# A change to a kernel

A Trainium2 kernel in raw Bass. Each change is traced through the code before it is run; then its result is given, and at the end why.

## The inputs

The reference program's inputs, by name, type and shape:

~~~text
x: float32 [1250, 512]
src: int32 [41250]
dst: int32 [41250]
edge_attr_8: float32 [41250, 8]
L0_gnn_ln_g: float32 [512]
L0_gnn_ln_b: float32 [512]
L0_gnn_Wq: float32 [512, 512]
L0_gnn_bq: float32 [512]
L0_gnn_Wk: float32 [512, 512]
L0_gnn_bk: float32 [512]
L0_gnn_Wv: float32 [512, 512]
L0_gnn_bv: float32 [512]
L0_gnn_W1: float32 [512, 512]
L0_gnn_b1: float32 [512]
L0_gnn_W2: float32 [512, 512]
L0_gnn_b2: float32 [512]
L0_mix_Wq: float32 [512, 512]
L0_mix_bq: float32 [512]
L0_mix_Wk: float32 [512, 512]
L0_mix_bk: float32 [512]
L0_mix_Wv: float32 [512, 512]
L0_mix_bv: float32 [512]
L0_mix_Wp: float32 [512, 512]
L0_mix_bp: float32 [512]
~~~

## The kernel

This version passes the check below. Parts that the changes do not touch are left out, as marked.

~~~python
import concourse.bass as bass
from concourse import mybir
from contextlib import ExitStack
F32 = mybir.dt.float32
BF16 = mybir.dt.bfloat16
I32 = mybir.dt.int32
U32 = mybir.dt.uint32
ALU = mybir.AluOpType
ACT = mybir.ActivationFunctionType
AX = mybir.AxisListType
N, D, H = 1250, 512, 8
HD = D // H
E = 41250
P = 128
NT = 10
NP = NT * P
LAST = N - (NT - 1) * P
KC = D // P
PIECES = ((0, 4), (4, 4), (8, 2))
HV = HD + 1
SCALE = HD ** -0.5
# ... lines 22 to 30 left out
X = 110
COLS = N + X
CELLS = NP * COLS
# ... lines 34 to 40 left out
PARTS = tuple(-(-(b - a) // 57) for a, b in zip((0,) + EDGE, EDGE))
# ... lines 42 to 53 left out
def blocks(g):
    d0, n = GROUPS[g]
    return ((0, P, 8), (P, LAST, 9), (N - d0, X, None)) if g == 2 else tuple((i * P, P, d0 // P + i) for i in range(4))
# ... lines 57 to 62 left out
        self.eng, self.sem, self.n = eng, sem, 0
    def inc(self, instruction):
        instruction.then_inc(self.sem, 1)
        self.n += 1
    def link(self, instruction):
        self.inc(instruction)
        self.eng.wait_ge(self.sem, self.n)
TAU = [("x", 0, k) for k in range(KC)]
for _j, (_t0, _n) in enumerate(PIECES):
    if _j < 2:
        TAU += [("x", _j + 1, k) for k in range(KC)]
    TAU += [("k", _t0 + i) for i in range(_n)]
TAU_OF = {what: i for i, what in enumerate(TAU)}
PROJ = []
for _j, (_t0, _n) in enumerate(PIECES):
    PROJ += [("q", _j, m) for m in range(KC)] + [("k", _j, m) for m in range(KC)] + [("v", _t0 + i) for i in range(_n)]
for _j, (_t0, _n) in enumerate(PIECES):
# ... lines 80 to 86 stand in the diff
    PROJ += [("my", _t)] + ([("zs", _t + 2)] if _t + 2 < NT else [])
PROJ_OF = {what: i for i, what in enumerate(PROJ)}
def gps_layer(nc, x, src, dst, w_edge, ln_g, ln_b, Wq, bq, Wk, bk, Wv, bv, W1, b1, W2, b2,
              mWq, mbq, mWk, mbk, mWv, mbv, mWp, mbp, out):
    ctx = ExitStack()
    with ctx:
        ctx.enter_context(nc.allow_non_contiguous_dma(reason="columns of biases; rows of edges"))
        def sb(name, shape, dt=F32):
            return ctx.enter_context(nc.sbuf_tensor(name, shape, dt))
        def sem(name):
            return ctx.enter_context(nc.semaphore(name))
        def dram(name, shape):
            return nc.dram_tensor(name, shape, F32).ap()
        w_tab = dram("w_tab", [CELLS, H])
        kv_rows = dram("kv_rows", [N, 2 * D])
        q_rows = dram("q_rows", [NP, D])
        state = dram("state", [NP, SW])
        XRES = sb("XRES", [P, NT, D])
        KT = sb("KT", [P, KC, N])
        QT = sb("QT", [P, KC, NP])
        V = sb("V", [P, NT, D])
        QMN = sb("QMN", [P, KC * NP])
# ... lines 109 to 112 left out
        AR = sb("AR", [P, 21568])
        ident = sb("ident", [P, P])
# ... lines 115 to 121 left out
        bias_row = [sb(f"bias_row{i}", [P, D]) for i in range(3)]
        cols = sb("cols", [P, 6, KC])
        qbias = sb("qbias", [P, KC])
        kbias = sb("kbias", [P, KC])
        mqneg = sb("mqneg", [P, KC])
        eps_c = sb("eps_c", [P, 1])
        MV = sb("MV", [P, NT, 2])
        stat = sb("stat", [P, 6])
        sq = sb("sq", [P, 2, NT])
        r1 = sb("r1", [P, NT])
        r2 = sb("r2", [P, NT])
        v2 = sb("v2", [P, NT])
        shift = sb("shift", [P, NT])
        gain = sb("gain", [P, NT])
        viol = sb("viol", [QL, 12])
        flag = sb("flag", [1, 1], I32)
        top = sb("top", [QL, 2, SLOTS])
        e_idx = sb("e_idx", [QL, SLOTS], U32)
        w_idx = sb("w_idx", [QL, SLOTS], U32)
        wx = sb("wx", [QL, SLOTS, H])
        xd = sb("xd", [X, NT], U32)
        MX = [sb(f"MX{g}", [P, NT, H]) for g in range(3)]
# ... lines 144 to 149 stand in the diff
        lstat = sb("lstat", [P, 6])
        lmv = sb("lmv", [P, NT, 2])
        lr = sb("lr", [P, 4, NT])
        idle = sb("idle", [1, 2])
        def ar(a, n, parts=P):
            return AR[0:parts, a:a + n]
        slot = [ar(2048 * i, 2048).rearrange("p (k n) -> p k n", k=KC) for i in range(4)]
        xnT = ar(8192, 5120).rearrange("p (k n) -> p k n", k=KC)
        x2T = [ar(13312 + 2048 * i, 2048).rearrange("p (k n) -> p k n", k=KC) for i in range(2)]
# ... lines 159 to 164 stand in the diff
        eK = ar(20488, 512)
        eQ = [ar(17408 + 1024 * i, 512) for i in range(2)]
        rQ = [ar(17920 + 1024 * i, 512) for i in range(2)]
        KVW = ar(8192, 2048).rearrange("p (k n) -> p k n", k=KC)
        W1T = ar(10240, 2048).rearrange("p (k n) -> p k n", k=KC)
        sWq, sWk, sWv, sMq = slot
        sMk, sMv, sMp, sW1 = slot[0], slot[1], slot[2], slot[3]
        sW2 = ar(14856, 2048).rearrange("p (k n) -> p k n", k=KC)
# ... lines 173 to 180 stand in the diff
        steps1250 = ar(20874, 330)
        lists = ar(21204, 10 * SLOTS, QL).rearrange("p (i s) -> p i s", s=SLOTS)
        QM = QMN[:, :].rearrange("p (k n) -> p k n", k=KC)
        num = QMN[:, :].rearrange("p (t d) -> p t d", t=NT)
        key = QMN[0:QL, 0:NCH * WIN].rearrange("p (k w) -> p k w", w=WIN)
        r2B = QMN[:, 1760:3040]
        same = QMN[0:QL, 3040:3520].bitcast(BF16).rearrange("p (j h) -> p j h", j=CJ)
        loser = QMN[0:QL, 3520:3850].rearrange("p (k j) -> p k j", k=NCH)
        e1 = QMN[0:QL, 4000:4330]
        e2 = QMN[0:QL, 4330:4660]
        zeq = QMN[0:QL, 4330:4660].rearrange("p (k j) -> p k j", k=NCH)
        cell = QMN[0:QL, 4660:4990].rearrange("p (k j) -> p k j", k=NCH)
        oneslot = QMN[0:QL, 0:SLOTS * X].rearrange("p (s x) -> p s x", s=SLOTS)
        oc1 = QMN[0:QL, 4000:4160].rearrange("p (c s) -> p c s", c=NT)
        cum = QMN[0:QL, 4160:4320].rearrange("p (c s) -> p c s", c=NT)
        slm = QMN[0:QL, 4320:4480].rearrange("p (c s) -> p c s", c=NT)
# ... lines 197 to 206 left out
        ws = [[ar(8192 + 1024 * i + 512 * hh, 512) for hh in range(2)] for i in range(2)] + [[bias_row[1 + hh][:, :] for hh in range(2)]]
# ... lines 208 to 235 left out
        bank = [ctx.enter_context(nc.psum_tensor(f"bank{i}", [P, 512], F32)) for i in range(8)]
# ... lines 237 to 245 left out
        s_cols = sem("columns_ready")
        s_row = sem("rows_loaded")
        s_w4 = [sem(f"weights_loaded{i}") for i in range(4)]
# ... lines 249 to 265 left out
        s_chk = sem("weights_to_check_loaded")
        s_kvx = [sem(f"loser_rows_loaded{i}") for i in range(3)]
        s_d, s_a, s_p = sem("dve_chain"), sem("act_chain"), sem("pool_chain")
        s_mvr = sem("moments_ready")
        s_sq1 = sem("root1_ready")
        s_v2 = sem("var2_ready")
        s_sq2 = sem("root2_ready")
        s_r2 = sem("gain2_ready")
        s_r2p = sem("gain2_spread")
        s_r2b = sem("gain2_row_ready")
        s_xn = sem("normed")
        s_res = sem("residual_ready")
        s_tt = sem("transposed")
        s_ta = sem("transposes_taken")
        s_td = sem("inputs2_ready")
# ... lines 281 to 286 stand in the diff
        s_vst = sem("v_rows_stored")
        s_mqn = sem("mix_q_min")
        s_mqe = sem("mix_q_parts")
        s_qm = sem("mix_q_ready")
        s_mkn = sem("mix_k_min")
        s_mke = sem("mix_k_exp")
        s_km = sem("mix_k_ready")
        s_kv = sem("mix_kv_summed")
        s_kve = sem("mix_kv_ready")
        s_z = sem("mix_z_ready")
        s_zb = sem("mix_z_copied")
        s_wl = [sem(f"tile_loaded{i}") for i in range(2)]
        s_pen = sem("mask_ready")
        s_s = sem("scores_ready")
        s_ttr = sem("weighted_ready")
# ... lines 302 to 353 left out
        def taken(eng, what):
            r = PROJ_OF[what]
            eng.wait_ge(s_pf[r % 4], r // 4 + 1)
        @block.sync
        def _(sp):
# ... lines 359 to 368 left out
            def empty(k):
# ... lines 370 to 375 left out
                parts = PARTS[k]
                for i in range(parts):
                    b, m = a * H + n // parts * i, n // parts
                    sp.dma_start(tabz[:, :, b:b + m], ztile[:, 0:m].unsqueeze(1).to_broadcast([P, NT, m])).then_inc(s_empty[k % 4], 16)
# ... lines 380 to 383 left out
            sp.dma_start(sWk, wv(Wk)).then_inc(s_w4[1], 16)
# ... lines 385 to 397 left out
            def load_tile(w):
# ... lines 399 to 404 left out
                if w == 0:
                    sp.wait_ge(s_pr, PROJ_OF["kvw", KC - 1] + 1)
# ... lines 407 to 426 left out
        def _(pool):
            pool.memset(ztile[:, :], EMPTY).then_inc(s_zt, 1)
            pool.memset(ident[:, :], 0.0).then_inc(s_const, 1)
# ... lines 430 to 434 left out
            pool.affine_select(out=ident[:, :], in_=ident[:, :], compare_op=ALU.not_equal, fill=1.0,
# ... lines 436 to 467 left out
            def general():
                pool.wait_ge(s_g0, 1)
                pool.dma_start(state.rearrange("(t p) c -> p t c", p=P), g_init.unsqueeze(1).to_broadcast([P, NT, SW])).then_inc(s_gw, 16)
# ... lines 471 to 484 left out
                with pool.Fori(0, GT) as i:
# ... lines 486 to 497 left out
                    pool.indirect_dma_start(out=state, out_offset=bass.IndirectOffsetOnAxis(ap=g_wi, axis=0),
                                            in_=g_new, in_offset=None,
                                            bounds_check=NP - 1, oob_is_err=False).then_inc(s_gw, 16)
# ... lines 501 to 513 left out
            pool.wait_ge(s_pr, len(PROJ))
# ... lines 515 to 517 left out
            for c in range(NT):
                if c >= 3:
                    pool.wait_ge(s_pv, 4 * (2 * NT + c - 2))
                pool.indirect_dma_start(out=KVx[c % 3][0:X, :], out_offset=None, in_=kv_rows,
# ... lines 522 to 524 left out
        def _(act):
# ... lines 526 to 535 left out
            act.dma_start(sWq, wv(Wq)).then_inc(s_w4[0], 16)
# ... lines 537 to 550 left out
            def gain_row(j):
                t0, n = PIECES[j]
                act.wait_ge(s_r2p, j + 1)
                act.activation(r2B[:, t0 * P:(t0 + n) * P], bank[6][:, 0:n * P], ACT.Copy).then_inc(s_r2b, 1)
            def take_x(j):
                t0, n = PIECES[j]
                for k in range(KC):
                    tau = TAU_OF["x", j, k]
                    act.wait_ge(s_tt, tau + 1)
                    act.activation(xnT[:, k, t0 * P:(t0 + n) * P], bank[tau % 2][:, 0:n * P], ACT.Copy).then_inc(s_ta, 1)
            def take_q(j):
                t0, n = PIECES[j]
                for m in range(KC):
                    r = PROJ_OF["q", j, m]
                    act.wait_ge(s_pr, r + 1)
                    if j == 0 and m == 0:
                        act.wait_ge(s_be, 1)
                    act.activation(QT[:, m, t0 * P:(t0 + n) * P], bank[2 + r % 4][:, 0:n * P], ACT.Identity,
                                   bias=qbias[:, m:m + 1], scale=SCALE).then_inc(s_pf[r % 4], 1)
            def k_rows(t):
                tau = TAU_OF["k", t]
                r = rows_of(t)
                act.wait_ge(s_tt, tau + 1)
                if t >= 2:
                    act.wait_ge(s_kvst[t % 2], 16 * (t // 2))
                act.activation(stg[t % 2][0:r, :], bank[tau % 2][0:r, :], ACT.Copy).then_inc(s_ta, 1)
                act.wait_ge(s_ta, tau + 1)
                act.dma_start(kv_rows[t * P:t * P + r, 0:D], stg[t % 2][0:r, :]).then_inc(s_kvst[t % 2], 16)
# ... lines 579 to 584 stand in the diff
            roots(1)
            for i, a in enumerate((bv, mbk, mbv)):
                act.dma_start(bias_row[i][:, :], a.partition_broadcast(P)).then_inc(s_row, 16)
            load_x(2)
            act.dma_start(sMq, wv(mWq)).then_inc(s_w4[3], 16)
            residual(0)
            for j in range(3):
                take_q(j)
                if j < 2:
                    gain_row(j + 1)
                    take_x(j + 1)
                if j == 0:
                    roots(2)
                if j < 2:
                    residual(j + 1)
                t0, n = PIECES[j]
                for t in range(t0, t0 + n):
                    k_rows(t)
            act.wait_ge(s_pr, PROJ_OF["mq", 0, 0])
# ... lines 604 to 606 left out
            act.mul(mqneg[:, :], cols[:, 4, :], -1.0).then_inc(s_a, 1)
            act.wait_ge(s_a, 1)
            def mix_q(j):
                t0, n = PIECES[j]
                for m in range(KC):
                    r = PROJ_OF["mq", j, m]
                    i = j * KC + m
                    act.wait_ge(s_pr, r + 1)
# ... lines 615 to 617 left out
                    act.activation(rQ[i % 2][:, 0:n * P], bank[2 + r % 4][:, 0:n * P], ACT.Relu, bias=cols[:, 4, m:m + 1]).then_inc(s_pf[r % 4], 1)
                    act.wait_ge(s_mqn, i + 1)
                    act.activation(eQ[i % 2][:, 0:n * P], eQ[i % 2][:, 0:n * P], ACT.Exp, scale=-1.0).then_inc(s_mqe, 1)
            def mix_k(t):
                act.wait_ge(s_mkn, t + 1)
                act.activation(eK, eK, ACT.Exp).then_inc(s_mke, 1)
            act.wait_ge(s_pr, PROJ_OF["v", NT - 1] + 1)
            act.dma_start(sW2, wv(W2)).then_inc(s_w2_l, 16)
            taken(act, ("v", NT - 1))
            act.dma_start(bias_row[0][:, :], b2.partition_broadcast(P)).then_inc(s_b2_l, 16)
            for j, (t0, n) in enumerate(PIECES):
                mix_q(j)
                if j == 2:
                    act.wait_ge(s_pr, PROJ_OF["mq", 2, KC - 1] + 1)
                    act.dma_start(sW1, wv(W1)).then_inc(s_w1_l, 16)
                for t in range(t0, t0 + n):
# ... lines 634 to 639 stand in the diff
                act.activation(W1T[:, m, :], bank[2 + r % 4][:, :], ACT.Copy).then_inc(s_pf[r % 4], 1)
# ... lines 641 to 647 stand in the diff
            def copy_z(t):
                act.wait_ge(s_z, 1)
                if t >= 2:
                    act.wait_ge(s_pr, PROJ_OF["zs", t - 2] + 1)
                act.activation(zb[t % 2].rearrange("p (h d) -> p h d", h=H), zN[:, t, :].unsqueeze(2).to_broadcast([P, H, HD]), ACT.Copy).then_inc(s_zb, 1)
            for what, to in (("w12", W12), ("kvw", KVW)):
                for m in range(KC):
                    r = PROJ_OF[what, m]
                    act.wait_ge(s_pr, r + 1)
                    act.activation(to[:, m, :], bank[2 + r % 4][:, :], ACT.Copy).then_inc(s_pf[r % 4], 1)
                if what == "w12":
                    copy_z(0)
                    copy_z(1)
            for t in range(2, NT):
                copy_z(t)
            def general():
# ... lines 664 to 666 left out
                for c in range(NT):
                    act.wait_ge(s_gp, NT + 3 * GT + 2 * c + 1)
                    act.activation(g_q, bank[0][:, :], ACT.Copy).then_inc(s_ga, 1)
# ... lines 670 to 680 left out
            def even_probs(u):
# ... lines 682 to 686 left out
                act.activation(PT[u % 2][0][:, 0:nb * P], bank[2][:, 0:nb * P], ACT.Copy).then_inc(s_ea, 1)
                if on_act(u):
                    act.wait_ge(s_t, 2 * u + 2)
                    act.activation(PT[u % 2][1][:, 0:nb * P], bank[3][:, 0:nb * P], ACT.Copy).then_inc(s_ed, 1)
            def keep(w):
                act.wait_ge(s_pv, 4 * w + 4)
                act.activation(num[:, w, :], bank[4 + w % 2][:, :], ACT.Copy).then_inc(s_vfa, 1)
            def change(w):
# ... lines 695 to 697 left out
                act.activation(fo.rearrange("p (h d) -> p h d", h=H), df[:, w % 2, :].unsqueeze(2).to_broadcast([P, H, HD]), ACT.Exp).then_inc(s_fo, 1)
            def inverse(c):
# ... lines 700 to 702 left out
                act.activation(tb.rearrange("p (h d) -> p h d", h=H), rd[:, c % 2, :].unsqueeze(2).to_broadcast([P, H, HD]), ACT.Copy).then_inc(s_rb, 1)
            def loser_k(c):
                act.wait_ge(s_kxp, c + 1)
                act.activation(KTx[c % 2][:, :, :].rearrange("p k n -> p (k n)"), bank[7][:, 0:KC * X], ACT.Copy).then_inc(s_kxe, 1)
# ... lines 707 to 710 left out
            def normed(b):
                act.wait_ge(s_lg, b + 1)
                for c in range(FIN[b][0], FIN[b][0] + FIN[b][1]):
                    act.activation(XRES[:, c, :], XRES[:, c, :], ACT.Identity, bias=lr[:, 3, c:c + 1], scale=lr[:, 2, c:c + 1]).then_inc(s_o, 1)
            for u in range(NU + 8):
# ... lines 716 to 732 left out
                if p == 3 and w == NW - 1 or p == 1 and w == NW + 1:
                    normed(w // NW)
        @block.tensor
        def _(pe):
            mm = nc.tensor.matmul
            def spread(j):
# ... lines 739 to 742 left out
                for i in range(n):
                    last = nc.tensor.transpose(bank[6][:, i * P:(i + 1) * P], r2[:, t0 + i:t0 + i + 1].to_broadcast([P, P]), ident[:, :])
                last.then_inc(s_r2p, 1)
            def take(tau):
                if tau >= 2:
                    pe.wait_ge(s_ta, tau - 1)
            def transpose_x(j):
                t0, n = PIECES[j]
                pe.wait_ge(s_xn, t0 + n)
                for k in range(KC):
                    tau = TAU_OF["x", j, k]
                    take(tau)
                    for i in range(n):
                        last = nc.tensor.transpose(bank[tau % 2][:, i * P:(i + 1) * P], ta[:, i, k * P:(k + 1) * P], ident[:, :])
                    last.then_inc(s_tt, 1)
            def proj(what):
                r = PROJ_OF[what]
# ... lines 760 to 779 stand in the diff
                for m in range(KC):
                    b = proj((what, j, m))
                    for k in range(KC):
                        last = mm(b[:, 0:n], w[:, k, m * P:(m + 1) * P], src_t(k), start=(k == 0), stop=(k == KC - 1))
                    last.then_inc(s_pr, 1)
            def row_proj(what, t, w, src_t):
                b = proj((what, t))
                for k in range(KC):
                    last = mm(b[:, :], src_t(k), w[:, k, :], start=(k == 0), stop=(k == KC - 1))
                last.then_inc(s_pr, 1)
            def k_rows(t):
                tau = TAU_OF["k", t]
                r = rows_of(t)
                take(tau)
                for k in range(KC):
                    last = nc.tensor.transpose(bank[tau % 2][0:r, k * P:(k + 1) * P], KT[:, k, t * P:t * P + r], ident[:, :])
                last.then_inc(s_tt, 1)
# ... lines 797 to 816 stand in the diff
                    taken(pe, ("k", j, m))
                for i in range(n):
                    k_rows(t0 + i)
            def loser_bases():
                pe.wait_ge(s_tot, 1)
                mm(bank[7][0:QL, 0:NT], tri[:, :], tot, start=True, stop=True)
                mm(bank[7][:, 16:16 + NT], ones[:, :], tot, start=True, stop=True).then_inc(s_base, 1)
            def loser_columns():
                pe.wait_ge(s_hot, 1)
                for s in range(SLOTS):
                    last = mm(bank[7][0:X, 32:32 + NT], oneslot[:, s, :], dmx[:, :, s], start=(s == 0), stop=(s == SLOTS - 1))
                last.then_inc(s_xdp, 1)
                pe.wait_ge(s_viol, 1)
                pe.wait_ge(s_xd, 1)
                mm(bank[7][0:1, 64:65], viol[:, 0:1], ones[:, 0:1], start=True, stop=True).then_inc(s_flagp, 1)
            pe.wait_ge(s_w4[3], 16)
            def kv_sum(t):
                r = rows_of(t)
                taken(pe, ("mv", t))
# ... lines 836 to 839 left out
                for k in range(KC):
                    last = mm(bank[6 + k // 2][:, (k % 2) * 2 * HV:(k % 2 + 1) * 2 * HV], KM[t % 2][0:r, k * P:(k + 1) * P],
                              VM[t % 2][0:r, 2 * k:2 * k + 2, :], start=(t == 0 and k % 2 == 0), stop=(t == NT - 1 and k % 2 == 1))
                last.then_inc(s_kv, 1)
            for j, (t0, n) in enumerate(PIECES):
                if j == 0:
                    pe.wait_ge(s_ta, len(TAU))
                qk("mq", j, sMq, lambda k: xnT[:, k, t0 * P:(t0 + n) * P])
                if j == 0:
                    pe.wait_ge(s_mk_l, 16)
                    pe.wait_ge(s_mv_l, 16)
                for t in range(t0, t0 + n):
                    if t == 0:
                        loser_bases()
                    row_proj("mk", t, sMk, lambda k: xnT[:, k, t * P:(t + 1) * P])
                    row_proj("mv", t, sMv, lambda k: xnT[:, k, t * P:(t + 1) * P])
                    if t == 0:
                        loser_columns()
                    if t:
# ... lines 859 to 880 stand in the diff
                last = nc.tensor.transpose(b[:, k * P:(k + 1) * P], kvBD[:, k, :], ident[:, :])
            last.then_inc(s_pr, 1)
            for m in range(KC):
                b = proj(("w12", m))
                for k in range(KC):
                    if m == 0:
                        taken(pe, ("w1t", k))
                    last = mm(b[:, :], W1T[:, k, m * P:(m + 1) * P], sW2[:, k, :], start=(k == 0), stop=(k == KC - 1))
                last.then_inc(s_pr, 1)
                if m == 1:
                    b = proj(("zt",))
# ... lines 892 to 898 stand in the diff
            for k in range(KC):
                b = proj(("kvw", k))
                mm(b[:, :], kvT[:, k, :], sMp[:, k, :], start=True, stop=True).then_inc(s_pr, 1)
            def scale_q(t):
                b = proj(("zs", t))
                pe.wait_ge(s_zb, t + 1)
                for k in range(KC):
                    last = nc.tensor.transpose(b[:, k * P:(k + 1) * P], zb[t % 2][:, k * P:(k + 1) * P], ident[:, :])
                last.then_inc(s_pr, 1)
            scale_q(0)
            scale_q(1)
            for k in range(KC):
                taken(pe, ("kvw", k))
            for t in range(NT):
                taken(pe, ("zs", t))
                row_proj("my", t, KVW, lambda k: QM[:, k, t * P:(t + 1) * P])
                if t + 2 < NT:
                    scale_q(t + 2)
            for i in range(4):
                pe.wait_ge(s_pf[i], (len(PROJ) + 3 - i) // 4)
            def general():
                for c in range(NT):
                    if c:
                        pe.wait_ge(s_g0, c + 1)
                    for k in range(KC):
                        last = nc.tensor.transpose(bank[0][:, k * P:(k + 1) * P], QT[:, k, c * P:(c + 1) * P], ident[:, :])
                    last.then_inc(s_gp, 1)
                pe.wait_ge(s_g0, NT + 1)
                with pe.Fori(0, GT) as i:
                    pe.wait_ge(s_g1, i + 1)
                    mm(bank[0][0:QL, 0:QL], g_of.to_broadcast([QL, QL]), ident[0:QL, 0:QL], start=True, stop=True).then_inc(s_gp, 1)
                    pe.wait_ge(s_g2, i + 1)
                    for h in range(H):
                        last = mm(bank[1 + h // 4][0:QL, (h % 4) * QL:(h % 4 + 1) * QL], g_ws[:, h:h + 1].to_broadcast([QL, QL]), ident[0:QL, 0:QL], start=True, stop=True)
                    last.then_inc(s_gp, 1)
                    pe.wait_ge(s_g4, i + 1)
                    mm(bank[3][0:QL, :], g_eq, g_r[:, H:H + D], start=True, stop=True)
                    mm(bank[4][0:QL, 0:H], g_eq, g_r[:, 0:H], start=True, stop=True).then_inc(s_gp, 1)
                for c in range(NT):
# ... lines 938 to 940 left out
                    for k in range(KC):
                        last = nc.tensor.transpose(bank[0][:, k * P:(k + 1) * P], g_prod[:, k * P:(k + 1) * P], ident[:, :])
# ... lines 943 to 946 left out
                    for k in range(KC):
                        last = mm(bank[1][:, :], g_q[:, k * P:(k + 1) * P], W12[:, k, :], start=(k == 0), stop=(k == KC - 1))
# ... lines 949 to 953 left out
            def scores(u):
# ... lines 955 to 966 left out
                for hh in range(2):
                    mm(bs[hh][:, 0:m], qs[hh], KT[64 * hh:64 * hh + 64, p, d0:d0 + m], start=True, stop=False)
                if g == 2:
                    for hh in range(2):
                        mm(bs[hh][:, m:n], qs[hh], KTx[c % 2][64 * hh:64 * hh + 64, p, :], start=False, stop=False)
                for hh in range(2):
                    mm(bs[hh][:, 0:n], identb[:, :], pen[w % 2][:, 0:n], start=False, stop=True).then_inc(s_s, 1)
            def transposes(u):
                g = u // 4 // NT
                for hh in range(2):
# ... lines 977 to 979 left out
                    for i, (a, rws, _) in enumerate(blocks(g)):
                        last = nc.tensor.transpose(bank[2 + hh][0:rws, i * P:(i + 1) * P], ws[u % 3][hh][:, a:a + rws], ident[:, :])
                    last.then_inc(s_t, 1)
            def values(u):
# ... lines 984 to 993 left out
                for i, (a, rws, t) in enumerate(bl):
                    for hh in range(2):
                        h = 2 * p + hh
                        v = V[0:rws, t, h * HD:(h + 1) * HD] if t is not None else KVx[c % 3][0:rws, D + h * HD:D + (h + 1) * HD]
                        last = mm(bank[4 + w % 2][64 * hh:64 * hh + 64, p * P:(p + 1) * P], v, PT[u % 2][hh][0:rws, i * P:(i + 1) * P],
                                  start=(i == 0), stop=(i == len(bl) - 1))
                last.then_inc(s_pv, 1)
            def turn(f, done):
                for p in range(KC):
                    last = nc.tensor.transpose(bank[7][:, p * P:(p + 1) * P], f[:, p * P:(p + 1) * P], ident[:, :])
                last.then_inc(done, 1)
            def factor(w):
                if 2 * NT - 2 <= w < NW - 2:
                    pe.wait_ge(s_kxe, w - 2 * NT + 3)
                elif w >= NW - 2:
                    pe.wait_ge(s_yd, w - 2 * NT)
                elif w > NT:
# ... lines 1011 to 1017 left out
            def ffn(c):
                pe.wait_ge(s_tb, c + 1)
                for k in range(KC):
                    last = mm(bank[7][:, :], tb[:, k * P:(k + 1) * P], W12[:, k, :], start=(k == 0), stop=(k == KC - 1))
                last.then_inc(s_y, 1)
            def loser_k(c):
# ... lines 1024 to 1027 left out
                for k in range(KC):
                    last = nc.tensor.transpose(bank[7][:, k * X:(k + 1) * X], KVx[c % 3][0:X, k * P:(k + 1) * P], ident[0:X, 0:X])
# ... lines 1030 to 1047 left out
        def _(dve):
# ... lines 1049 to 1064 left out
            def detect(k):
                span = view(key, key.offset + k * WIN + 1, (key.ap[0], (1, CJ), (1, HALO - 1)))
                ch.link(v.tensor_tensor(same, span, key[:, k, HALO:WIN].unsqueeze(2).to_broadcast([QL, CJ, HALO - 1]), ALU.is_equal))
                ch.link(v.tensor_reduce(loser[:, k, :], same, AX.X, ALU.max))
                ch.link(v.scalar_tensor_tensor(out=loser[:, k, :], in0=dc[:, k, :], scalar=float(AHEAD[k]), in1=loser[:, k, :], op0=ALU.is_ge, op1=ALU.max))
                v.scalar_tensor_tensor(out=idx[0:QL, k, :], in0=loser[:, k, :], scalar=FAR, in1=cell[:, k, :], op0=ALU.mult, op1=ALU.add).then_inc(s_idx, 1)
            def order_checks():
                ch.link(v.tensor_tensor(dtmp, dwin[:, :, HALO:WIN], dwin[:, :, HALO - 1:WIN - 1], ALU.is_lt))
                ch.link(v.tensor_reduce(viol[:, 1:2], dtmp, AX.XY, ALU.max))
                ch.link(v.tensor_tensor(dtmp, dwin[:, :, HALO:WIN], dwin[:, :, 0:CJ], ALU.is_equal))
                ch.link(v.tensor_reduce(viol[:, 2:3], dtmp, AX.XY, ALU.max))
            def marker_check():
                dve.wait_ge(s_chk, 16)
                ch.link(v.tensor_scalar(zeq[:, :, :].rearrange("p k j -> p (k j)"), wchk[:, :, 0], EMPTY, None, ALU.is_equal))
                ch.link(v.tensor_reduce(viol[:, 6:7], zeq, AX.XY, ALU.max))
            def place_checks():
                ch.link(v.tensor_tensor(dtmp, dc[:, :, :], limits[0:QL, :].unsqueeze(2).to_broadcast([QL, NCH, CJ]), ALU.is_ge))
                ch.link(v.tensor_reduce(viol[:, 3:4], dtmp, AX.XY, ALU.max))
                for i in range(2):
                    ch.link(v.tensor_reduce(viol[:, 4 + i:5 + i], dc[:, READY[i]:NCH, :], AX.XY, ALU.min))
# ... lines 1085 to 1102 left out
            def normed(j):
                t0, n = PIECES[j]
                if j:
                    dve.wait_ge(s_tt, TAU_OF["x", j - 1, KC - 1] + 1)
                for i in range(n):
                    t = t0 + i
                    v.tensor_scalar(ta[:, i, :], XRES[:, t, :], MV[:, t, 0:1], r1[:, t:t + 1], ALU.subtract, ALU.mult).then_inc(s_xn, 1)
                dve.wait_ge(s_sq2, j + 1)
                v.reciprocal(r2[:, t0:t0 + n], sq[:, 1, t0:t0 + n]).then_inc(s_r2, 1)
            def take_x(j):
                t0, n = PIECES[j]
                if j == 2:
                    dve.wait_ge(s_pr, PROJ_OF["v", 3] + 1)
                dve.wait_ge(s_r2b, j + 1)
                for k in range(KC):
                    tau = TAU_OF["x", j, k]
# ... lines 1119 to 1135 stand in the diff
                r = PROJ_OF["k", j, m]
                dve.wait_ge(s_pr, r + 1)
                v.tensor_scalar(KT[:, m, a:b], bank[2 + r % 4][:, 0:b - a], kbias[:, m:m + 1], None, ALU.add).then_inc(s_pf[r % 4], 1)
            def take_v(t):
                r = PROJ_OF["v", t]
                dve.wait_ge(s_pr, r + 1)
# ... lines 1142 to 1167 stand in the diff
                if t == 1:
                    normed(2)
                detect(6 + t)
            for m in range(KC):
                take_k(1, m)
                detect(10 + m)
            take_x(2)
            for t in range(4, 8):
                take_v(t)
                detect(10 + t)
            for m in range(KC):
                take_k(2, m)
                detect(18 + m)
            for t in range(8, NT):
                take_v(t)
            place_checks()
# ... lines 1184 to 1194 left out
            ch.link(v.tensor_reduce(viol[:, 7:8], flat(loser), AX.X, ALU.add))
# ... lines 1196 to 1209 left out
            ch.link(v.tensor_tensor(oc1, tc_.unsqueeze(1).to_broadcast([QL, NT, SLOTS]), iota[0:QL, 0:NT].unsqueeze(2).to_broadcast([QL, NT, SLOTS]), ALU.is_equal))
            ch.link(v.tensor_tensor(oc1, oc1, ok.unsqueeze(1).to_broadcast([QL, NT, SLOTS]), ALU.mult))
            ch.link(v.tensor_tensor_scan(flat(cum), flat(oc1), ones[:, 0:1].to_broadcast([QL, NT * SLOTS]), 0.0, ALU.add, ALU.mult))
            v.tensor_reduce(tot, oc1, AX.X, ALU.add).then_inc(s_tot, 1)
            dve.wait_ge(s_tot, 1)
            ch.link(v.tensor_tensor(adj, tot, cum[:, :, SLOTS - 1], ALU.subtract))
            ch.link(v.tensor_tensor(dmx, oc1, dl.unsqueeze(1).to_broadcast([QL, NT, SLOTS]), ALU.mult))
            dve.wait_ge(s_base, 1)
            ch.link(v.tensor_tensor(adj, bank[7][0:QL, 0:NT], adj, ALU.add))
            ch.link(v.tensor_reduce(viol[:, 8:9], bank[7][0:QL, 16:16 + NT], AX.X, ALU.max))
            ch.link(v.tensor_scalar(viol[:, 8:9], viol[:, 8:9], float(X), None, ALU.is_gt))
            ch.link(v.tensor_tensor(slm, cum, adj.unsqueeze(2).to_broadcast([QL, NT, SLOTS]), ALU.add))
            ch.link(v.tensor_tensor(slm, slm, oc1, ALU.mult))
            ch.link(v.tensor_reduce(sl, slm.rearrange("p c s -> p s c"), AX.X, ALU.add))
# ... lines 1224 to 1227 left out
            v.tensor_tensor(oneslot, sl.unsqueeze(2).to_broadcast([QL, SLOTS, X]), iota[0:QL, 0:X].unsqueeze(1).to_broadcast([QL, SLOTS, X]), ALU.is_equal).then_inc(s_hot, 1)
            v.tensor_reduce(viol[:, 0:1], viol[:, 1:9], AX.X, ALU.max).then_inc(s_viol, 1)
            dve.wait_ge(s_xdp, 1)
            v.tensor_copy(xd[:, :], bank[7][0:X, 32:32 + NT]).then_inc(s_xd, 1)
            dve.wait_ge(s_flagp, 1)
            v.tensor_copy(flag[:, :], bank[7][0:1, 64:65]).then_inc(s_flag, 1)
            def mix_q(j):
                t0, n = PIECES[j]
                for m in range(KC):
                    i = j * KC + m
                    dve.wait_ge(s_mqe, i + 1)
                    taken(dve, ("mq", j, m))
                    v.tensor_tensor(QM[:, m, t0 * P:(t0 + n) * P], eQ[i % 2][:, 0:n * P], rQ[i % 2][:, 0:n * P], ALU.add).then_inc(s_qm, 1)
            def mix_k(t):
                r = PROJ_OF["mk", t]
                dve.wait_ge(s_pr, r + 1)
                v.tensor_tensor(zK, bank[2 + r % 4][:, :], bias_row[1][:, :], ALU.add).then_inc(s_pf[r % 4], 1)
                taken(dve, ("mk", t))
                v.tensor_scalar(eK, zK, 0.0, None, ALU.min).then_inc(s_mkn, 1)
                r = PROJ_OF["mv", t]
                dve.wait_ge(s_pr, r + 1)
                if t >= 2:
                    dve.wait_ge(s_kv, t - 1)
                v.tensor_tensor(VM[t % 2][:, :, 0:HD], bank[2 + r % 4][:, :].rearrange("p (h c) -> p h c", h=H),
                                bias_row[2][:, :].rearrange("p (h c) -> p h c", h=H), ALU.add).then_inc(s_pf[r % 4], 1)
# ... lines 1253 to 1255 left out
            dve.wait_ge(s_pr, PROJ_OF["v", NT - 1] + 1)
# ... lines 1257 to 1266 left out
            ch.link(v.memset(ksE, 0.0))
            for b in range(2):
                got = bank[6 + b][:, 0:4 * HV].rearrange("p (k c) -> p k c", k=2)
                for a in range(2):
                    q = slice(64 * a, 64 * a + 64)
                    v.tensor_copy(kvBD[q, 2 * b:2 * b + 2, 64 * a:64 * a + 64], got[q, :, HV * a:HV * a + HD])
                    for k in range(2):
                        h = 4 * b + 2 * k + a
                        v.tensor_copy(ksE[q, 2 * b + k, h:h + 1], got[q, k, HV * a + HD:HV * a + HV])
            v.memset(nmx[0:1, 1, 0:1], 0.0).then_inc(s_kve, 1)
            dve.wait_ge(s_b2_l, 16)
            r = PROJ_OF["ball",]
            dve.wait_ge(s_pr, r + 1)
            v.tensor_tensor(bias_row[0][:, :], bank[2 + r % 4][:, :], bias_row[0][:, :], ALU.add).then_inc(s_pf[r % 4], 1)
            taken(dve, ("ball",))
            dve.wait_ge(s_mbp_l, 16)
            ch.link(v.tensor_tensor(bias_row[0][:, :], bias_row[0][:, :], bias_row[1][:, :], ALU.add))
            dve.wait_ge(s_res, NT)
            for t in range(NT):
                last = v.tensor_tensor(XRES[:, t, :], XRES[:, t, :], bias_row[0][:, :], ALU.add)
            ch.link(last)
            r = PROJ_OF["zt",]
            dve.wait_ge(s_pr, r + 1)
            v.reciprocal(zN.rearrange("p t h -> p (t h)"), bank[2 + r % 4][:, 0:NT * H]).then_inc(s_pf[r % 4], 1)
            taken(dve, ("zt",))
            v.memset(nmx[0:1, 0, 0:1], 0.0).then_inc(s_z, 1)
            def scale_q(t):
                r = PROJ_OF["zs", t]
                q = QM[:, :, t * P:(t + 1) * P]
                dve.wait_ge(s_pr, r + 1)
                v.tensor_tensor(q, bank[2 + r % 4][:, :].rearrange("p (k n) -> p k n", k=KC), q, ALU.mult).then_inc(s_pf[r % 4], 1)
            scale_q(0)
            scale_q(1)
            for t in range(NT):
                r = PROJ_OF["my", t]
                dve.wait_ge(s_pr, r + 1)
                v.tensor_tensor(XRES[:, t, :], bank[2 + r % 4][:, :], XRES[:, t, :], ALU.add).then_inc(s_pf[r % 4], 1)
                if t + 2 < NT:
                    scale_q(t + 2)
            def general():
                gc = Count(dve, s_gd)
                heads = lambda a: a.rearrange("p (h d) -> p h d", h=H)
                over = lambda a: a.unsqueeze(2).to_broadcast([QL, H, HD])
# ... lines 1310 to 1319 left out
                with dve.Fori(0, GT) as i:
# ... lines 1321 to 1329 left out
                    gc.link(v.tensor_reduce(g_last, g_prod[0:QL, 0:QL], AX.X, ALU.max))
# ... lines 1331 to 1333 left out
                    gc.link(v.tensor_reduce(g_sc, heads(g_prod[0:QL, :]), AX.X, ALU.add))
# ... lines 1335 to 1337 left out
                    for b in range(2):
                        gc.link(v.tensor_tensor(g_b[:, 4 * b:4 * b + 4, :], bank[1 + b][0:QL, 0:4 * QL].rearrange("p (h e) -> p h e", h=4),
                                                g_pen.unsqueeze(1).to_broadcast([QL, 4, QL]), ALU.add))
                    gc.link(v.tensor_reduce(g_tm, g_b, AX.X, ALU.max))
# ... lines 1342 to 1354 left out
                for c in range(NT):
# ... lines 1356 to 1360 left out
                    v.tensor_tensor(heads(g_prod), heads(g_st[:, 2 * H:SW]), g_rec.unsqueeze(2).to_broadcast([P, H, HD]), ALU.mult).then_inc(s_g6, 1)
# ... lines 1362 to 1403 left out
            def denominators(w):
# ... lines 1405 to 1407 left out
                before = den if g == 2 else DG[0]
                ch.link(v.tensor_tensor(den[:, c, :], before[:, c, :], fo.rearrange("p (h d) -> p h d", h=H)[:, :, 0], ALU.mult))
                ch.link(v.tensor_tensor(den[:, c, :], den[:, c, :], DG[g][:, c, :], ALU.add))
                if g == 2:
                    ch.link(v.tensor_scalar(den[:, c, :], den[:, c, :], 1e-16, None, ALU.add))
                    v.reciprocal(rd[:, w % 2, :], den[:, c, :]).then_inc(s_r, 1)
# ... lines 1414 to 1438 left out
            def digits(b):
# ... lines 1440 to 1443 left out
                mean = lambda m: lmv[:, t, 0:1].to_broadcast([P, n, m])
# ... lines 1445 to 1450 left out
                ch.link(v.tensor_tensor(y, y, lr[:, 1, t].unsqueeze(2).to_broadcast([P, n, 51]), ALU.mult))
                v.tensor_scalar(dg[:, :, 3:6], y[:, :, 48:51], 0.5, None, ALU.is_gt)
                ch.link(v.tensor_scalar(ht, y[:, :, 0:48], 0.5, None, ALU.is_gt))
                v.tensor_tensor(dg[:, :, 6:8], dg[:, :, 4:6], dg[:, :, 3:4].to_broadcast([P, n, 2]), ALU.mult)
                four = lambda a: a.rearrange("p t (a b) -> p t a b", b=16)
                ch.link(v.tensor_tensor(four(ht), four(ht), down16[:, :].unsqueeze(1).unsqueeze(1).to_broadcast([P, n, 3, 16]), ALU.mult))
                v.tensor_tensor(dg[:, :, 8:9], dg[:, :, 6:7], dg[:, :, 7:8], ALU.mult)
                ch.link(v.tensor_reduce(dg[:, :, 0:3], four(ht), AX.X, ALU.max))
# ... lines 1459 to 1475 left out
                ch.link(v.tensor_tensor(hb, iota[:, 0:16].unsqueeze(1).unsqueeze(1).to_broadcast([P, n, 2, 16]),
                                        dg[:, :, 9:11].unsqueeze(3).to_broadcast([P, n, 2, 16]), ALU.is_equal))
                ch.link(v.tensor_tensor(ht[:, :, 0:32], ht[:, :, 0:32], dg[:, :, 8:9].to_broadcast([P, n, 32]), ALU.mult))
# ... lines 1479 to 1530 left out
~~~

## The check

Each version is built for the chip and then run in the instruction-level simulator with its race detector on. The run must end, and the outputs must be finite and agree with the reference within bounds. A version can fail by a data race, a semaphore race, a deadlock, NaN or inf, wrong values, a read of memory that it has not written, or a refusal by the build. The simulator fills memory that was never written with NaN and refuses most reads of bytes that still belong to an earlier tile.

## Change 1, to the kernel above

~~~diff
--- before.py
+++ after.py
@@ -80,7 +80,7 @@
     PROJ += [("mq", _j, m) for m in range(KC)]
     for i in range(_n):
         PROJ += [("mk", _t0 + i), ("mv", _t0 + i)]
-PROJ += [("ball",)] + [("w1t", m) for m in range(KC)] + [("den", j) for j in range(3)] + [("kvt",)]
+PROJ += [("parts",)] + [("w1t", m) for m in range(KC)] + [("ball",)] + [("den", j) for j in range(3)] + [("kvt",)]
 PROJ += [("w12", 0), ("w12", 1), ("zt",), ("w12", 2), ("w12", 3)] + [("kvw", k) for k in range(KC)]
 PROJ += [("zs", 0), ("zs", 1)]
 for _t in range(NT):
@@ -144,6 +144,7 @@
         DG = [sb(f"DG{g}", [P, NT, H]) for g in range(3)]
         den = sb("den", [P, NT, H])
         nmx = sb("nmx", [P, 4, 2])
+        fourth = sb("fourth", [P, H])
         df = sb("df", [P, 2, H])
         rd = sb("rd", [P, 2, H])
         down16 = sb("down16", [P, 16])
@@ -159,6 +160,8 @@
         ta = ar(17408, 2048).rearrange("p (t d) -> p t d", t=4)
         stg = [ar(19520 + 512 * i, 512) for i in range(2)]
         crow = ar(19520, P, 6 * KC)
+        folds = [ar(19520 + 512 * i, 512) for i in range(2)]
+        ball = ar(20488, 512)
         KM = [ar(13312 + 512 * i, 512) for i in range(2)]
         VM = [ar((14336, 19456)[i], 520).rearrange("p (h c) -> p h c", h=H) for i in range(2)]
         zK = ar(19976, 512)
@@ -173,8 +176,8 @@
         W12 = slot[1]
         kvBD = ar(12288, 512).rearrange("p (k n) -> p k n", k=KC)
         kvT = ar(12800, 512).rearrange("p (k n) -> p k n", k=KC)
-        ksE = ar(17408, KC * H).rearrange("p (k h) -> p k h", k=KC)
-        dT = ar(17952, NP, H)
+        ksE = ar(17408, KC * 32).rearrange("p (k h) -> p k h", k=KC)
+        dT = ar(17952, NP)
         zN = ar(21032, NT * H).rearrange("p (t h) -> p t h", t=NT)
         zb = [ar(19520 + 512 * i, 512) for i in range(2)]
         iota_i = ar(20544, 330).bitcast(I32)
@@ -281,6 +284,8 @@
         s_pr = sem("projected")
         s_pf = [sem(f"projection_taken{i}") for i in range(4)]
         s_bp = sem("biases_folded")
+        s_fq = sem("query_parts_copied")
+        s_fk = sem("key_parts_copied")
         s_be = sem("biases_ready")
         s_krow = sem("k_rows_staged")
         s_kvst = [sem(f"kv_rows_stored{i}") for i in range(2)]
@@ -579,6 +584,8 @@
                 taken(act, ("v", t))
                 act.dma_start(kv_rows[t * P:t * P + r, D:2 * D], V[0:r, t, :]).then_inc(s_vst, 16)
             roots(0)
+            act.wait_ge(s_bp, 2)
+            act.activation(folds[1], bank[5][:, :], ACT.Copy).then_inc(s_fk, 1)
             gain_row(0)
             take_x(0)
             act.dma_start(sWv, wv(Wv)).then_inc(s_w4[2], 16)
@@ -634,6 +641,9 @@
                     mix_k(t)
             act.wait_ge(s_km, NT)
             act.dma_start(bias_row[1][:, :], mbp.partition_broadcast(P)).then_inc(s_mbp_l, 16)
+            r = PROJ_OF["parts",]
+            act.wait_ge(s_pr, r + 1)
+            act.activation(ball, bank[2 + r % 4][:, :], ACT.Copy).then_inc(s_pf[r % 4], 1)
             for m in range(KC):
                 r = PROJ_OF["w1t", m]
                 act.wait_ge(s_pr, r + 1)
@@ -641,7 +651,7 @@
             for j, (t0, n) in enumerate(PIECES):
                 r = PROJ_OF["den", j]
                 act.wait_ge(s_pr, r + 1)
-                act.activation(dT[:, t0 * P:(t0 + n) * P], bank[2 + r % 4][0:H, 0:n * P], ACT.Copy).then_inc(s_pf[r % 4], 1)
+                act.activation(dT[:, t0 * P:(t0 + n) * P], bank[2 + r % 4][:, 0:n * P], ACT.Copy).then_inc(s_pf[r % 4], 1)
             r = PROJ_OF["kvt",]
             act.wait_ge(s_pr, r + 1)
             act.activation(kvT.rearrange("p k n -> p (k n)"), bank[2 + r % 4][:, :], ACT.Copy).then_inc(s_pf[r % 4], 1)
@@ -760,20 +770,28 @@
                 if r >= 4:
                     pe.wait_ge(s_pf[r % 4], r // 4)
                 return bank[2 + r % 4]
-            def fold(i):
-                pe.wait_ge(s_w4[i], 16)
-                if i == 0:
-                    pe.wait_ge(s_cols, 1)
-                w = (sWq, sWk, sWv)[i]
-                if i:
-                    pe.wait_ge(s_be, i)
-                if i < 2:
+            def parts(b, c, w):
+                for k in range(KC):
+                    last = mm(b[32 * k:32 * k + 32, :], cols[:, c, k:k + 1].to_broadcast([P, 32]), w[:, k, :], start=True, stop=True)
+                return last
+            def fold_parts():
+                pe.wait_ge(s_cols, 1)
+                pe.wait_ge(s_w4[0], 16)
+                parts(bank[7], 1, sWq).then_inc(s_bp, 1)
+                pe.wait_ge(s_w4[1], 16)
+                parts(bank[5], 1, sWk).then_inc(s_bp, 1)
+            def fold_sums():
+                pe.wait_ge(s_fq, 1)
+                pe.wait_ge(s_fk, 1)
+                for i in range(2):
                     for m in range(KC):
-                        for k in range(KC):
-                            last = mm(bank[7][:, 4 * i + m:4 * i + m + 1], w[:, k, m * P:(m + 1) * P], cols[:, 1, k:k + 1], start=(k == 0), stop=(k == KC - 1))
-                else:
-                    for k in range(KC):
-                        last = mm(bank[7][:, :], cols[:, 1, k:k + 1].to_broadcast([P, P]), w[:, k, :], start=(k == 0), stop=(k == KC - 1))
+                        last = mm(bank[7][:, KC * i + m:KC * i + m + 1], folds[i][:, m * P:(m + 1) * P], fourth[:, 0:1], start=True, stop=True)
+                last.then_inc(s_bp, 1)
+            def fold_row():
+                pe.wait_ge(s_w4[2], 16)
+                pe.wait_ge(s_be, 2)
+                for k in range(KC):
+                    last = mm(bank[7][:, :], cols[:, 1, k:k + 1].to_broadcast([P, P]), sWv[:, k, :], start=(k == 0), stop=(k == KC - 1))
                 last.then_inc(s_bp, 1)
             def qk(what, j, w, src_t):
                 n = PIECES[j][1] * P
@@ -797,20 +815,19 @@
             pe.wait_ge(s_const, 14)
             pe.wait_ge(s_col, 96)
             nc.tensor.transpose(bank[7][:, 32:32 + 6 * KC], crow, ident[0:6 * KC, 0:6 * KC]).then_inc(s_colp, 1)
-            fold(0)
+            fold_parts()
             spread(0)
             transpose_x(0)
+            fold_sums()
             for j, (t0, n) in enumerate(PIECES):
                 pe.wait_ge(s_td, KC * (j + 1))
                 qk("q", j, sWq, lambda k: x2T[j % 2][:, k, 0:n * P])
                 if j < 2:
                     spread(j + 1)
                     transpose_x(j + 1)
-                if j == 0:
-                    fold(1)
                 qk("k", j, sWk, lambda k: x2T[j % 2][:, k, 0:n * P])
                 if j == 0:
-                    fold(2)
+                    fold_row()
                 for i in range(n):
                     row_proj("v", t0 + i, sWv, lambda k: x2T[j % 2][:, k, i * P:(i + 1) * P])
                 for m in range(KC):
@@ -859,22 +876,22 @@
                         kv_sum(t - 1)
             kv_sum(NT - 1)
             pe.wait_ge(s_w2_l, 16)
-            b = proj(("ball",))
-            for k in range(KC):
-                last = mm(b[:, :], cols[:, 5, k:k + 1].to_broadcast([P, P]), sW2[:, k, :], start=(k == 0), stop=(k == KC - 1))
-            last.then_inc(s_pr, 1)
+            parts(proj(("parts",)), 5, sW2).then_inc(s_pr, 1)
             pe.wait_ge(s_w1_l, 16)
             for m in range(KC):
                 b = proj(("w1t", m))
                 for i in range(KC):
                     last = nc.tensor.transpose(b[:, i * P:(i + 1) * P], sW1[:, i, m * P:(m + 1) * P], ident[:, :])
                 last.then_inc(s_pr, 1)
+            b = proj(("ball",))
+            taken(pe, ("parts",))
+            mm(b[:, :], fourth[:, 0:1].to_broadcast([P, P]), ball, start=True, stop=True).then_inc(s_pr, 1)
             pe.wait_ge(s_kve, 1)
             pe.wait_ge(s_qm, KC * 3)
             for j, (t0, n) in enumerate(PIECES):
                 b = proj(("den", j))
                 for k in range(KC):
-                    last = mm(b[0:H, 0:n * P], ksE[:, k, :], QM[:, k, t0 * P:(t0 + n) * P], start=(k == 0), stop=(k == KC - 1))
+                    last = mm(b[32 * k:32 * k + 32, 0:n * P], ksE[:, k, :], QM[:, k, t0 * P:(t0 + n) * P], start=True, stop=True)
                 last.then_inc(s_pr, 1)
             b = proj(("kvt",))
             for k in range(KC):
@@ -892,7 +909,7 @@
                     for j in range(3):
                         taken(pe, ("den", j))
                     for t in range(NT):
-                        last = nc.tensor.transpose(b[:, t * H:(t + 1) * H], dT[:, t * P:(t + 1) * P], ident[0:H, 0:H])
+                        last = mm(b[:, t * H:(t + 1) * H], dT[:, t * P:(t + 1) * P], fourth[:, :], start=True, stop=True)
                     last.then_inc(s_pr, 1)
             pe.wait_ge(s_mp_l, 16)
             taken(pe, ("kvt",))
@@ -1119,17 +1136,19 @@
                     dve.wait_ge(s_ta, tau + 1)
                     v.scalar_tensor_tensor(out=x2T[j % 2][:, k, 0:n * P], in0=xnT[:, k, t0 * P:(t0 + n) * P], scalar=cols[:, 0, k:k + 1],
                                            in1=r2B[:, t0 * P:(t0 + n) * P], op0=ALU.mult, op1=ALU.mult).then_inc(s_td, 1)
-            def fold(i):
-                dve.wait_ge(s_bp, i + 1)
-                if i == 0:
-                    ch.link(v.tensor_tensor(qbias[:, :], bank[7][:, 0:KC], cols[:, 2, :], ALU.add))
-                    v.tensor_scalar(qbias[:, :], qbias[:, :], SCALE, None, ALU.mult).then_inc(s_be, 1)
-                elif i == 1:
-                    v.tensor_tensor(kbias[:, :], bank[7][:, KC:2 * KC], cols[:, 3, :], ALU.add).then_inc(s_be, 1)
-                    dve.wait_ge(s_be, 2)
-                else:
-                    dve.wait_ge(s_row, 48)
-                    ch.link(v.tensor_tensor(bias_row[0][:, :], bank[7][:, :], bias_row[0][:, :], ALU.add))
+            def fold_parts():
+                dve.wait_ge(s_bp, 1)
+                v.tensor_copy(folds[0], bank[7][:, :]).then_inc(s_fq, 1)
+            def fold_sums():
+                dve.wait_ge(s_bp, 3)
+                ch.link(v.tensor_tensor(qbias[:, :], bank[7][:, 0:KC], cols[:, 2, :], ALU.add))
+                v.tensor_scalar(qbias[:, :], qbias[:, :], SCALE, None, ALU.mult).then_inc(s_be, 1)
+                v.tensor_tensor(kbias[:, :], bank[7][:, KC:2 * KC], cols[:, 3, :], ALU.add).then_inc(s_be, 1)
+                dve.wait_ge(s_be, 2)
+            def fold_row():
+                dve.wait_ge(s_bp, 4)
+                dve.wait_ge(s_row, 48)
+                ch.link(v.tensor_tensor(bias_row[0][:, :], bank[7][:, :], bias_row[0][:, :], ALU.add))
             def take_k(j, m):
                 t0, n = PIECES[j]
                 a, b = t0 * P, min((t0 + n) * P, N)
@@ -1142,26 +1161,27 @@
                 v.tensor_tensor(V[:, t, :], bank[2 + r % 4][:, :], bias_row[0][:, :], ALU.add).then_inc(s_pf[r % 4], 1)
             dve.wait_ge(s_const, 14)
             v.tensor_copy(identb[:, :], ident[:, :])
+            ch.link(v.tensor_reduce(fourth[:, :], ident[:, :].rearrange("p (k h) -> p h k", k=KC)[:, 0:H, :], AX.X, ALU.add))
             moments(0)
+            normed(0)
             dve.wait_ge(s_colp, 1)
             v.tensor_copy(cols[:, :, :].rearrange("p i k -> p (i k)"), bank[7][:, 32:32 + 6 * KC]).then_inc(s_cols, 1)
-            normed(0)
             dve.wait_ge(s_cols, 1)
+            fold_parts()
             take_x(0)
-            fold(0)
+            fold_sums()
             moments(1)
             normed(1)
             edges()
             detect(0)
             detect(1)
-            fold(1)
             order_checks()
             for m in range(KC):
                 take_k(0, m)
                 detect(2 + m)
             moments(2)
             take_x(1)
-            fold(2)
+            fold_row()
             marker_check()
             for t in range(4):
                 take_v(t)
~~~

### Trace

1. Hunks in order.
- PROJ: `("ball",)` becomes `("parts",)`, four w1t, `("ball",)`, so there is one more entry.
- `fourth` [P,8]: 32 bytes per partition.
- `folds` at AR 19520..20544 (aliases stg and crow); `ball` at 20488..21000 (aliases eK, clips zb[1]).
- `ksE` grows to 17408..17536, and `dT` becomes 128 partitions at 17952..19232.
- Semaphores `s_fq` and `s_fk`.
- ACT: bank 5 to folds[1]; parts bank to `ball`; den copy on 128 partitions.
- PE: `fold(i)` becomes `fold_parts`, `fold_sums`, `fold_row`; the ball and den products become column tiles; zt becomes matmuls with `fourth`.
- DVE: builds `fourth`, moves `normed(0)` before the cols copy, and has three fold functions.

2. PROJ indices. q, k and v give 34; mq gives 12 and mk/mv 20, so parts = 66 (bank 4). w1t = 67..70, ball = 71 (bank 5), den = 72..74, kvt = 75, w12 = 76, 77, zt = 78, w12 = 79, 80, kvw = 81..84, zs = 85, 86, my0 = 87, and the length is 105. The tail wait `(len(PROJ) + 3 - i) // 4` gives 27, 26, 26, 26. Residue 0 holds r = 0..104, which is 27 entries. The counts match.

3. Can the new order deadlock?
- PE r=66 waits s_pf[2] >= 16, which is r=62 taken by DVE.
- r=70 waits s_pf[2] >= 17, which needs parts taken. ACT takes parts after `s_km` reaches NT and before any w1t, and `s_km` needs only work issued earlier.
- r=71 waits s_pf[3] >= 17 (w1t 0, ACT). `taken(pe, ("parts",))` also wants 17 on s_pf[2], already met at r=70.
- kvt r=75 waits s_pf[3] >= 18, which is DVE taking ball. DVE reaches it after incrementing `s_kve`, and PE issues ball before waiting for `s_kve`.
- zt r=78 waits for r=74 (ACT). kvw 82 waits for zt, taken by DVE before `s_z`; ACT's `copy_z(0)` comes after all w12 copies.
No cycle appears. Increments of one s_pf by different engines stay ordered, because PE does not reuse a bank before its previous take.

4. Start-up. DVE: moments(0), `normed(0)` waiting `s_sq2 >= 1`, cols, fold_parts (`s_bp >= 1`), take_x(0), fold_sums (`s_bp >= 3`). ACT: roots(0), wait `s_bp >= 2`, copy, gain_row(0), take_x(0). PE: `s_cols`, weights 0 and 1, two incs, spread(0), transpose_x(0), fold_sums. Does moving `normed(0)` before cols close a loop? It needs ACT's roots(0), which precedes ACT's `s_bp` wait, and roots needs moments(0), which is earlier on DVE. PE fold_parts then runs and feeds both copiers. `s_w4[1]` comes from `sp.dma_start(sWk, ...)`; some sp lines before it are left out, and nothing printed there waits on PE. Wv is loaded by ACT after take_x(0) and is first needed in fold_row, so the loop stays open.

5. Is bank 7 safe? The transpose result at 32:56 is read by the cols copy, and PE waits `s_cols` before overwriting. DVE's copy to folds[0] signals `s_fq`, which PE awaits before writing columns 0..7. fold_row waits `s_be >= 2`: the first increment follows the linked qbias read and the second is the kbias read itself. Bank 5 is read by ACT, which signals `s_fk`; PE waits for it before q r=3 writes bank 5. No collision is left between these pairs.

6. `s_be` now gets its first two increments from consecutive DVE instructions. Could ACT's `wait_ge(s_be, 1)` be met by the kbias one? The Trainium skill's PSUM page calls the VectorE queue strict FIFO, so the first increment is the qbias one.

7. Legality of `b[32 * k:32 * k + 32, :]`. lhsT is [128,32], rhs [128,512], and the output is 512 fp32, one bank, at start 0/32/64/96. The Trainium skill's TensorE page allows those output starts as column tiles. Each of the four has `start=True`, clearing only its own quadrant, and nothing accumulates. All 128 partitions are written before the 128-partition reads. Row groups do not differ, so the row-tile collision warning does not apply.

8. Values. `fourth` reduces ident viewed as k=4, h=32 over k, keeping h<8. Hence fourth[p,h] = 1 exactly when p%32 == h. Column 0 selects partitions 0, 32, 64, 96, one copy of each chunk's product, so `folds[i]` against it gives the full bias sum, at columns 0..3 for q and 4..7 for k as DVE reads them. `ball` gives the same sum repeated over 128 rows. Does den lose something? ksE[:,k,:] has heads 2k and 2k+1 in its 32 columns, the rest zero from the full memset; row 32k+h of dT is chunk k's part. `dT` slice transposed times `fourth` gives [128 tokens, 8 heads] with the four chunks summed. Columns tH up to 80 match the reciprocal. Correct.

9. First writes of `fourth`. DVE writes it linked. PE reads it first in fold_sums after `s_fq`, a later DVE increment behind that linked wait. ident is complete by `s_const >= 14`.

10. Aliases of folds.
- crow 19520..19544+ (128 columns, 24 partitions): PE reads it before the first `s_bp` increment, and DVE writes after that.
- stg[0]: ACT's k_rows(0) waits `s_tt` of ("k",0), issued after fold_sums on PE, whose matmuls complete in order.
- ta ends at 19456 and iota_i starts at 20544, so both are clear.

11. Aliases of `ball`. ACT writes after `s_km >= NT`. The instruction that raises s_km is left out (1253 to 1255).

12. dT now covers partitions 8..127 over rQ and eQ[1]. PE waits `s_qm >= 12` before den, so DVE has read them all; the ACT copy follows `s_pr`. The ksE memset stays inside eQ[0]. Tile loads wait for kvw 3, after zt's reads. No overlap is live.

13. Removed waits. `wait_ge(s_w4[1])` now sits in fold_parts, before the k projection; `s_w4[2]` is in fold_row before v. The `s_row` wait remains. DVE's `s_be >= 2` stays ahead of take_k, and ACT's `s_be >= 1` stays for q.

14. Nothing printed fails. The riskiest new access is ACT's write of `ball` over eK, closed by `act.wait_ge(s_km, NT)`; the second is bank 5 borrowed before q, closed by `pe.wait_ge(s_fk, 1)`. The remaining risk lies in left-out lines: early users of AR 19648..20544, and sp before sWk. The forecast is a pass.

Verdict before the run: it passes the check (chance of passing: 84 in 100).

### Result

The version passed the check. It also gave the right result on a Trainium2 chip.

## Why change 1 passed

A near version failed with a data race:

~~~text
RaceCondition: Single-core race (core 0)
WRITE(AR) without proper synchronization with prior op READ(AR) which is PE instruction #16, but this WRITE is only synchronized with PE instructions through #5.
Prior Instruction I-2967 :  PE Matmult out=[dt.float32@bank0_set+256:[[512, 128], [1, 128]]] in=[dt.float32@ident_set:[[128, 128], [1, 128]], dt.float32@AR_set+18432:[[21568, 128], [1, 128]]] start_tensor_calc=True stop_tensor_calc=True is_transpose=True tile_size=(128, 128) tile_position=(0, 0) 
[cut]
~~~

From that version to this one:

~~~diff
--- before.py
+++ after.py
@@ -161,5 +161,5 @@
         stg = [ar(19520 + 512 * i, 512) for i in range(2)]
         crow = ar(19520, P, 6 * KC)
-        folds = [ar(17408 + 1024 + 512 * i, 512) for i in range(2)]
+        folds = [ar(19520 + 512 * i, 512) for i in range(2)]
         ball = ar(20488, 512)
         KM = [ar(13312 + 512 * i, 512) for i in range(2)]
~~~

`folds` is written while `ta` still waits to be transposed. DVE runs `normed(0)`, which fills `ta` at 17408..19456, and then `fold_parts`. Its `dve.wait_ge(s_bp, 1)` covers only the crow transpose and the four query matmuls. On PE, `transpose_x(0)` comes later. The line that keeps this right is `folds = [ar(19520 + 512 * i, 512) for i in range(2)]`, 64 words past the end of `ta`. Of the earlier users that are printed, only crow (19520..19648) overlaps `folds[0]`, and PE reads it before its first `s_bp` increment.

The near version put `folds[0]` at 18432..18944, exactly `ta[:, 2, :]`, and `folds[1]` at 18944..19456, exactly `ta[:, 3, :]`. Counting PE from 1: crow is 1, the parts are 2 to 5 and 6 to 9, spread 10 to 13, and the first transposes 14 to 17. Number 16 is i = 2, k = 0: it reads AR+18432 into bank0+256, as the message prints. The message's "through #5" fits `s_bp >= 1`, so the unnamed writer is likely DVE's `v.tensor_copy(folds[0], bank[7][:, :])`. The same layout would also replace normalised rows before their transposes (wrong values). The deciding rule comes from the code and the message: an engine's write over live bytes must wait for their reader on another engine.

The trace in hindsight. The forecast was right. Step 10 decided it: "ta ends at 19456" against a start of 19520 is the separation the near version lacked. Step 10 also says "crow 19520..19544+"; with 128 columns it ends at 19648, which changes nothing. Step 14 ranked `ball` over eK as riskiest, while the near run shows that `folds`, laid over `ta`, is what really broke. The recounts of PROJ, the s_pf waits and the `fourth` selection hold. Steps 4 and 11 rested partly on left-out lines (sp before sWk, the s_km increment), as did the doubt about early users of AR 19648..20544; the pass leaves no fault there in this run. Step 11 did not test `ball` against iota_i and steps1250, which it also overlaps.

To carry over. When a new scratch buffer is laid over a shared arena, compute its word range against each buffer live at that moment, and check that the writer's wait covers the other engine's last read, not only the producer of the copied data.
